# A change to a kernel

A Trainium2 kernel in raw Bass for eight cores. Each change is traced through the code before it is run; then its result is given, and at the end why.

## The inputs

From the reference program:

~~~python
kernel_name = 'mk_macaron_d1_jaxref_r4_f9b17d'
~~~

The reference program's inputs, by name, type and shape, before any split over the cores:

~~~text
L0_attn_x: float32 [4, 512, 512]
L0_attn_Wq: float32 [2048, 512]
L0_attn_Wk: float32 [2048, 512]
L0_attn_Wv: float32 [2048, 512]
L0_attn_Wa: float32 [2048, 512]
L0_attn_ba: float32 [2048]
L0_attn_Wb: float32 [16, 512]
L0_attn_bb: float32 [16]
L0_attn_qconv_w: float32 [2048, 4]
L0_attn_qconv_b: float32 [2048]
L0_attn_kconv_w: float32 [2048, 4]
L0_attn_kconv_b: float32 [2048]
L0_attn_vconv_w: float32 [2048, 4]
L0_attn_vconv_b: float32 [2048]
L0_attn_Wg: float32 [2048, 512]
L0_attn_Wo: float32 [512, 2048]
L0_attn_ln_w: float32 [128]
L0_attn_ln_b: float32 [128]
L0_ffn_lut: float32 [16]
L0_ffn_gate_idx: int32 [1376, 512]
L0_ffn_up_idx: int32 [1376, 512]
L0_ffn_down_idx: int32 [512, 1376]
~~~

## The kernel

This version passes the check below. Parts that the changes do not touch are left out, as marked.

~~~python
from contextlib import ExitStack
import concourse.bass as bass
from concourse import mybir
F32 = mybir.dt.float32
F32R = mybir.dt.float32r
BF16 = mybir.dt.bfloat16
I32 = mybir.dt.int32
U8 = mybir.dt.uint8
U16 = mybir.dt.uint16
ALU = mybir.AluOpType
ACT = mybir.ActivationFunctionType
CORES = 8
P = 128
B, T, HID = 4, 512, 512
H, D, K = 16, 128, 4
N = H
INTER, LUT = 1376, 16
KH = HID // P
OT = (INTER + P - 1) // P
OLAST = INTER - (OT - 1) * P
TT = T // P
EPS = 1e-5
TL = T * B // CORES
TO = TL // P
SUP, BLK = 32, 8
# ... lines 26 to 30 left out
GU_AT = [2 * KH * P * o for o in range(OT)]
# ... lines 32 to 38 left out
def after(eng, sem, n):
    if n > 0:
        eng.wait_ge(sem, n)
# ... lines 42 to 53 left out
def identity_step(pool, ident, sem):
    pool.memset(ident[:, :], 0.0).then_inc(sem, 1)
    pool.wait_ge(sem, 1)
    pool.affine_select(out=ident[:, :], in_=ident[:, :], compare_op=ALU.not_equal, fill=1.0, base=0,
                       pattern=[[-1, P]], channel_multiplier=1).then_inc(sem, 1)
def row_stats(dve, x, n, st, mv, ve, stats):
# ... lines 60 to 65 left out
    dve.tensor_scalar(ve[:, :], mv[:, :, 1], EPS, None, ALU.add).then_inc(stats, 1)
# ... lines 67 to 74 left out
def quantised_ffn(nc, xt, ident, x, lut, idx_d, gu_d, wd_d, W, w, w_in):
    with ExitStack() as ctx:
# ... lines 77 to 94 left out
        half = s_.sb("half", [P, TT])
# ... lines 96 to 170 left out
        def _(pool):
            identity_step(pool, ident, consts_done)
            pool.memset(half[:, :], -0.5).then_inc(consts_done, 1)
# ... lines 174 to 177 left out
            pool.tensor_tensor(rstd[:, :], ve[:, :], half[:, :], ALU.pow).then_inc(rstd_done, 1)
        @block.tensor
        def _(pe):
            pe.wait_ge(consts_done, 2)
            pe.wait_ge(xn_done, TT)
            for k in range(KH):
                for t in range(TT):
                    last = pe.transpose(po[k][:, t * P:(t + 1) * P], xn[:, t, k * P:(k + 1) * P], ident[:, :])
                last.then_inc(tp_done, 1)
            pe.wait_ge(tp_free, KH)
            for o in range(OT):
                m = rows(o)
                pe.wait_ge(look, STEP * (o + 1))
                for mat, (bank, sem) in enumerate(((pg, gate_done), (pu, up_done))):
                    after(pe, sil_done if mat == 0 else h_done, o)
                    for k in range(KH):
                        last = pe.matmul(bank[0:m, :], weight(o, mat, k), xnT[:, k, :], start=(k == 0), stop=(k == KH - 1))
                    last.then_inc(sem, 1)
            for p in range(OT, PIECES):
                pe.wait_ge(look, STEP * (p + 1))
                first = 2 * (p - OT)
                pe.wait_ge(h_done, min(first + 2, OT))
                for t in range(TT):
                    for a in range(first, min(first + 2, OT)):
                        m = rows(a)
                        last = pe.matmul(po[t][:, :], hT[0:m, a, t * P:(t + 1) * P],
                                         lev[p % 2][0:m, 0, (a - first) * HID:(a - first + 1) * HID],
# ... lines 205 to 207 left out
        def _(act):
# ... lines 209 to 244 left out
            for p in range(PIECES):
# ... lines 246 to 251 left out
                if p == 0:
                    for k in range(KH):
                        act.wait_ge(tp_done, k + 1)
                        act.activation(xnT[:, k, :], po[k][:, :], ACT.Copy).then_inc(tp_free, 1)
# ... lines 256 to 259 left out
        def _(dve):
# ... lines 261 to 312 left out
            for t in range(TT):
                dve.wait_ge(o_done, TT * (WP - 1) + t + 1)
                dve.scalar_tensor_tensor(xt[:, t, :], po[t][:, :], 0.5, xt[:, t, :], ALU.mult, ALU.add).then_inc(y_done, 1)
MATS = "kvqag"
BACK = K // 2 * 2
def projections(nc, xt, ident, w, w_in, x1, live, k_d, v_d, a_d, q_d, g_d, b_d, gk_d, gq_d, W, cw_d, ba, Wb, bb):
    with ExitStack() as ctx:
# ... lines 320 to 338 left out
        FT, QT, BT = T // P, TL // P, P // BLK
        same = s_.sb("same", [P, BT, BLK])
# ... lines 341 to 348 left out
        half = s_.sb("half", [P, TT])
# ... lines 350 to 379 left out
        def _(sp):
# ... lines 381 to 390 left out
            for i in range(H // HC):
                hs = slice(i * HC, (i + 1) * HC)
# ... lines 393 to 411 left out
        def _(pool):
            pool.memset(half[:, :], -0.5).then_inc(consts_done, 1)
            pool.wait_ge(consts_done, 1)
            pool.wait_ge(stats, 2 * TT + 1)
            pool.tensor_tensor(rstd[:, :], ve[:, :], half[:, :], ALU.pow).then_inc(rstd_done, 1)
# ... lines 417 to 430 left out
        def _(pe):
            pe.wait_ge(xn_done, TT)
            for k in range(KH):
                after(pe, tp_free, k - 1)
                for t in range(TT):
                    last = pe.transpose(tp[k % 2][:, t * P:(t + 1) * P], xn[:, t, k * P:(k + 1) * P], ident[:, :])
# ... lines 437 to 442 left out
            def gram(h):
# ... lines 444 to 447 left out
                for f in range(FT):
# ... lines 449 to 451 left out
                    else:
                        both = kqh.rearrange("p (i c) t -> p i c t", c=QSUP)[:, 1:3, 4 * (f - QT):4 * (f - QT) + 4, :]
                        bank = tp[0][:, QT * P:] if f == FT - QT else tp[1][:, 0:QT * P]
                        last = pe.matmul(bank, own, both, start=True, stop=True)
# ... lines 456 to 458 left out
            for n, (h, m) in enumerate(UNITS):
# ... lines 460 to 472 left out
                if n == 0:
                    pe.wait_ge(b_done, 2)
                    for f in range(FT):
                        last = pe.transpose(tp[1][:, f * N:(f + 1) * N], be[:, 1, f * P:(f + 1) * P], ident[0:H, 0:H])
# ... lines 477 to 483 left out
        def _(act):
# ... lines 485 to 487 left out
            def split_w(n):
# ... lines 489 to 491 left out
                act.activation(wh[h % 2][:, i, :, :], w[h % 2][:, i, :, :], ACT.Copy).then_inc(wh_done, 1)
            for n in range(M):
                split_w(n)
            for k in range(KH):
                act.wait_ge(tp_done, k + 1)
                act.activation(xh[:, k, :], tp[k % 2][:, :], ACT.Copy).then_inc(xh_done, 1)
                act.activation(xnT[:, k, :], tp[k % 2][:, :], ACT.Copy).then_inc(tp_free, 1)
# ... lines 499 to 504 left out
            for n, (h, m) in enumerate(UNITS):
# ... lines 506 to 526 left out
                if m == "a":
                    act.wait_ge(silu_done, conv_no(M * h) + 1)
                    after(act, gram_mm, h - 1)
                    act.activation(kc[h % 2][:, :].rearrange("p (c t) -> p c t", t=SUP), res_of(h, "k"), ACT.Copy).then_inc(kc_done, 1)
                if n == 0:
                    act.wait_ge(nbT_mm, 1)
                    act.activation(nbT[:, :, :].rearrange("p f n -> p (f n)"), tp[1][:, 0:FT * N], ACT.Copy).then_inc(nbT_done, 1)
# ... lines 534 to 536 left out
        def _(dve):
# ... lines 538 to 548 left out
            dve.tensor_scalar(be[:, 1, :], be[:, 0, :], -1.0 / D, None, ALU.mult).then_inc(b_done, 1)
# ... lines 550 to 561 left out
            def blocks_of(h):
                dve.wait_ge(gram_cut, 2 * h + 2)
                for out, chunks in ((gk[:, 0:FT - QT + 1, h, :], gm[:, 0:FT - QT + 1, :]), (gk[:, FT - 1:, h, :], gm[:, FT:FT + 1, :]),
                                    (gq[:, :, h, :], gm[:, FT - 1::QT, :])):
                    ins = dve.tensor_reduce(out, chunks.rearrange("p f (b t) -> p f t b", t=BLK), mybir.AxisListType.X, ALU.add)
                ins.then_inc(gram_done, 1)
            for n, (h, m) in enumerate(UNITS):
                if m not in "kvq":
                    if m == "a":
                        silu(n - 1)
                    elif h:
# ... lines 573 to 580 left out
                for j in range(1, K):
                    if j > 1:
                        dve.wait_ge(taps, (K - 2) * c + j - 1)
                    ins = dve.scalar_tensor_tensor(yt[:, j:wdt], p[:, 0:wdt - j], cw[:, h, i, K - 1 - j:K - j], yt[:, j:wdt],
                                                   ALU.mult, ALU.add)
# ... lines 586 to 593 left out
def scan(nc, k_d, v_d, a_d, q_d, b_d, gk_d, gq_d, o, al_d):
    with ExitStack() as ctx:
        s_ = Space(nc, ctx, "sc")
        GR = 2
        HG = N // GR
        HEADS = [slice(g * HG, (g + 1) * HG) for g in range(GR)]
        TILE = P // SUP
        TG = HG // TILE
        CB = HG * BLK
        two = lambda name, shape: [s_.sb(f"{name}{u}", shape) for u in range(2)]
# ... lines 604 to 611 left out
        HB = BLK // 2
# ... lines 613 to 621 left out
        W = two("W", [P, NB - 1, HG, BLK])
        WF = two("WF", [P, HG, SUP])
        wS = two("wS", [CB, D])
        wF = two("wF", [P, TG, D])
        X = [s_.sb(f"X{g}", [CB, NB - 1, 2, HG * (SUP - BLK)]) for g in range(GR)]
        kx = s_.sb("kx", [P, NB, N, BLK])
        XF = [s_.sb(f"XF{g}", [P, TG, 2, TILE * SUP]) for g in range(GR)]
        kS = two("kS", [P, GR * TG, D])
        S = two("S", [P, HG, D])
        aT = s_.sb("aT", [N, D])
        Ab = s_.sb("Ab", [P, N, D])
        ident = s_.sb("ident", [P, P])
        busy = s_.sb("busy", [P, 512], BF16)
        mask = s_.sb("mask", [CB, HG])
        mask_t = s_.sb("mask_t", [P, TILE])
        pU = s_.ps("pU")
        pZ = s_.ps("pZ", GR)
        pC = s_.ps("pC", GR)
        pX = s_.ps("pX")
        pT = s_.ps("pT")
        pW = s_.ps("pW")
        sem, sems = s_.sem, s_.sems
        consts, cleared = sem("consts"), sem("cleared")
        CONSTS, CLEARED = 8, 13
        in_done, v_in, gq_in = sems("in_done", 2), sems("v_in", 2), sems("gq_in", 2)
        g_in = sem("g_in")
        kb_done, r_done, dp_step, de_done = (sem(x) for x in ("kb_done", "r_done", "dp_step", "de_done"))
        f_done, n_step = sem("f_done"), sem("n_step")
        x_mm, x_out, kx_done = (sem(x) for x in ("x_mm", "x_out", "kx_done"))
        t_mm, t_out, al_st, al_ld = (sem(x) for x in ("t_mm", "t_out", "al_st", "al_ld"))
        dq_done = sem("dq_done")
        z_mm, w_mm, w_out, c_mm, u_mm = (sems(x, GR) for x in ("z_mm", "w_mm", "w_out", "c_mm", "u_mm"))
        chain, w_done, wf_done, zf, z_add = (sems(x, GR) for x in ("chain", "w_done", "wf_done", "zf", "z_add"))
        r_out = sems("r_out", GR)
        s_dec, s_sum, os_done = (sems(x, GR) for x in ("s_dec", "s_sum", "os_done"))
        om_done, o_step = sem("om_done"), sem("o_step")
        block = ctx.enter_context(nc.Block())
        def is_q(c):
            return c >= QSUP
        def nq(c):
            return max(0, c - QSUP)
        def loads(c):
            return 16 * sum(4 if is_q(i) else 3 for i in range(c % 2, c + 1, 2))
        def blocks(ap):
            return ap.rearrange("p n (j t) -> p j n t", j=NB)
        CH = 9
        CHAIN = NB * CH
# ... lines 669 to 675 stand in the diff
        kt_no = lambda c, g: g if c == 0 else al_no(c - 1) + 1 + g
        wf_no = lambda c, g: al_no(c) + 1 + GR + g
        def x_no(c, p):
            return p if c == 0 else XS + XALL * (c - 1) + p + min(p // 2, GR)
        def xf_no(c, g):
            return x_no(c + 1, 2 * g + 1) + 1
        def pc(g, c, j):
            c, rem = (c, SUP - (j + 1) * BLK) if j < NB - 1 else (c + 1, SUP)
            w = (1 + is_q(c)) * HG * rem
            return pC[g][:, 0:w].rearrange("p (i n t) -> p i n t", i=1 + is_q(c), n=HG)
        def incoming(g, c, j):
            return pc(g, c, j - 1) if j else pc(g, c - 1, NB - 1)
# ... lines 688 to 700 stand in the diff
        def keys(eng, c):
            u = c % 2
            eng.wait_ge(in_done[u], loads(c))
            if c >= 2:
                eng.wait_ge(x_mm, x_no(c - 2, XS - 1) + 1)
                if c >= 3:
                    eng.wait_ge(x_mm, xf_no(c - 3, GR - 1) + 1)
                for g in range(GR):
                    after(eng, z_mm[g], c - 2)
            eng.tensor_tensor(kbq[u][:, 0, :, :], k[u][:, :, :], b[u][:, 1, :, :], ALU.mult).then_inc(kb_done, 1)
        @block.sync
        def _(sp):
            def load(c):
                u = c % 2
                if c >= 2:
                    sp.wait_ge(kb_done, c - 1)
                    sp.wait_ge(dp_step, DP * (c - 1))
                    sp.wait_ge(r_done, c - 1)
                    sp.wait_ge(kx_done, c - 1)
                    sp.wait_ge(x_mm, xf_no(c - 2, GR - 1) + 1)
                    sp.wait_ge(t_mm, kt_no(c - 2, GR - 1) + 1)
                    if is_q(c - 2):
                        for g in range(GR):
                            sp.wait_ge(z_mm[g], c - 1)
                for dst, src in ((k, k_d), (a, a_d)):
                    sp.dma_start(dst[u][:, :, :], src[:, c]).then_inc(in_done[u], 16)
                sp.dma_start(b[u][:, :, :, :], b_d[c:c + 1].broadcast_to([P, 2, N, SUP])).then_inc(in_done[u], 16)
                if is_q(c):
                    sp.dma_start(kbq[u][:, 1, :, :], q_d[:, c - QSUP]).then_inc(in_done[u], 16)
            def load_grams(c):
                after(sp, f_done, c)
                after(sp, n_step, 12 * (c - 1) + 6)
                for j in range(NB):
                    src = gk_d[c:c + 1, j, 1:].rearrange("c t n s -> c t (n s)").broadcast_to([P, BLK - 1, N * BLK])
                    sp.dma_start(Gr[:, :, j, :, :].rearrange("p t n s -> p t (n s)"), src).then_inc(g_in, 16)
            def load_values(c):
                u = c % 2
                if c >= 2:
                    for g in range(GR):
                        sp.wait_ge(chain[g], CHAIN * (c - 1))
                    after(sp, om_done, BLK * nq(c - 1))
                sp.dma_start(r[u][:, :, :], v_d[:, c]).then_inc(v_in[u], 16)
            def load_queries(c):
                u = c % 2
                after(sp, o_step, BLK * nq(c - 1))
                sp.dma_start(Gq[u][:, :, :, :, :], gq_d[c - QSUP:c - QSUP + 1].broadcast_to([P, NB, BLK, N, BLK])).then_inc(gq_in[u], 16)
# ... lines 747 to 749 left out
            for c in range(NSUP):
                if c < LAST:
                    load(c + 1)
                if c < LAST - 1:
# ... lines 754 to 756 left out
                    for g in range(GR):
                        after(sp, s_dec[g], c)
                    sp.dma_start(Ab[:, :, :], al_d[c:c + 1].broadcast_to([P, N, D])).then_inc(al_ld, 16)
                if c < LAST:
# ... lines 761 to 765 left out
        def _(pool):
            identity_step(pool, ident, consts)
# ... lines 768 to 776 left out
            pool.affine_select(out=mask_t[:, :], in_=mask_t[:, :], compare_op=ALU.is_ge, fill=0.0, base=0,
                               pattern=[[-SUP, TILE]], channel_multiplier=1).then_inc(consts, 1)
            pool.wait_ge(consts, 7)
            pool.affine_select(out=mask_t[:, :], in_=mask_t[:, :], compare_op=ALU.is_ge, fill=0.0, base=SUP - 1,
                               pattern=[[SUP, TILE]], channel_multiplier=-1).then_inc(consts, 1)
            pool.wait_ge(consts, CONSTS)
            pool.wait_ge(cleared, CLEARED)
            def decays(c):
                u = c % 2
                if c >= 2:
                    for g in range(GR):
# ... lines 788 to 810 left out
            def solve_rows(c):
                u = c % 2
                pool.wait_ge(g_in, 16 * NB * (c + 1))
                pool.wait_ge(dp_step, DP * (c + 1))
                if c >= 2:
                    for g in range(GR):
                        pool.wait_ge(chain[g], CHAIN * (c - 1))
                n = 12 * c
                dec = Dp[:, :, :, :, :].rearrange("p j n s t -> p (j n) s t")
                gram = Gr[:, :, :, :, :].rearrange("p t j n s -> p t (j n) s")
                for h in range(2):
                    kn = KN[u][:, h, :, :, :, :].rearrange("p j n t s -> p (j n) t s")
                    for t in range(1, HB):
                        at = HB * h + t
                        pool.tensor_tensor(kn[:, :, t, 0:t], gram[:, at - 1, :, HB * h:at], dec[:, :, HB * h:at, at], ALU.mult).then_inc(n_step, 1)
                pool.tensor_tensor(KF[u][:, :, :, :, :].rearrange("p j n t s -> p (j n) t s"),
                                   gram[:, HB - 1:, :, 0:HB].rearrange("p t n s -> p n t s"),
                                   dec[:, :, 0:HB, HB:BLK].rearrange("p n s t -> p n t s"), ALU.mult).then_inc(f_done, 1)
                f = KN[u][:, :, :, :, :, :].rearrange("p h j n t s -> p (h j n) (t s)")
                pool.wait_ge(n_step, n + 6)
                pool.tensor_tensor(pq[:, :, 0:2], f[:, :, 9:15:5], f[:, :, 4:10:5], ALU.mult).then_inc(n_step, 1)
                pool.tensor_tensor(pq[:, :, 2:3], f[:, :, 14:15], f[:, :, 8:9], ALU.mult).then_inc(n_step, 1)
                pool.wait_ge(n_step, n + 8)
                pool.tensor_tensor(f[:, :, 8:14:5], f[:, :, 8:14:5], pq[:, :, 0:2], ALU.add).then_inc(n_step, 1)
                pool.tensor_tensor(f[:, :, 12:13], f[:, :, 12:13], pq[:, :, 2:3], ALU.add).then_inc(n_step, 1)
                pool.wait_ge(n_step, n + 10)
                pool.tensor_tensor(pq[:, :, 2:3], f[:, :, 13:14], f[:, :, 4:5], ALU.mult).then_inc(n_step, 1)
                pool.wait_ge(n_step, n + 11)
                pool.tensor_tensor(f[:, :, 12:13], f[:, :, 12:13], pq[:, :, 2:3], ALU.add).then_inc(n_step, 1)
            def q_pairs(c):
                u = c % 2
                pool.wait_ge(gq_in[u], 16 * (nq(c) // 2 + 1))
                for s in range(BLK):
                    f = Gq[u][:, :, s, :, s:]
                    pool.tensor_tensor(f, f, Dp[:, :, :, s, s + 1:], ALU.mult).then_inc(dq_done, 1)
            def o_mult(c):
                u = c % 2
                pool.wait_ge(dq_done, BLK * nq(c + 1))
                for lo, hi in ((0, NB),) if c < LAST else ((0, NB - 1), (NB - 1, NB)):
                    for g in range(GR):
                        pool.wait_ge(r_out[g], NB * nq(c) + hi)
                    for s in range(BLK):
                        f = Gq[u][:, lo:hi, s, :, s:]
                        e = blocks(r[u][:, :, :])[:, lo:hi, :, s:s + 1]
                        ins = pool.tensor_tensor(f, f, e.broadcast_to([P, hi - lo, N, BLK - s]), ALU.mult)
                        if hi == NB:
                            ins.then_inc(om_done, 1)
            def state_decay(c, g):
                pool.wait_ge(al_ld, 16 * (c + 1))
                pool.wait_ge(z_mm[g], c + 1)
                after(pool, s_sum[g], ROWS * c)
                pool.tensor_tensor(S[g][:, :, :], S[g][:, :, :], Ab[:, HEADS[g], :], ALU.mult).then_inc(s_dec[g], 1)
            decays(0)
            solve_rows(0)
            pool.wait_ge(kb_done, 1)
            keys(pool, 1)
            for c in range(NSUP):
                if c and is_q(c - 1):
                    o_mult(c - 1)
                if c < LAST:
                    decays(c + 1)
                    solve_rows(c + 1)
                if c < LAST - 1:
                    state_decay(c, 0)
                    state_decay(c, 1)
                if c < LAST and is_q(c + 1):
                    q_pairs(c + 1)
                if c + 2 < NSUP:
                    keys(pool, c + 2)
            o_mult(LAST)
        @block.tensor
        def _(pe):
            def turn(no, srcs):
                after(pe, t_out, no)
                for i, src in enumerate(srcs):
                    rows_ = src.shape[1]
                    last = pe.transpose(pT[0:rows_, i * D:(i + 1) * D], src, ident[:, :])
                last.then_inc(t_mm, 1)
            def tiles(t, first):
                return [t[:, first + TILE * i:first + TILE * (i + 1), :].rearrange("p n t -> p (n t)") for i in range(TG)]
            def k_tiles(c, g):
                pe.wait_ge(in_done[c % 2], loads(c))
                turn(kt_no(c, g), tiles(k[c % 2], g * HG))
            def decay_rows(c):
                pe.wait_ge(dp_step, DP * (c + 1))
                turn(al_no(c), [suf[c % 2][:, 0, :]])
            def cross(c, j, g):
                u, rem = c % 2, SUP - (j + 1) * BLK
                if j == 0 and g == 0:
                    pe.wait_ge(kx_done, c + 1)
                    pe.wait_ge(kb_done, c + 1)
                    pe.wait_ge(in_done[u], loads(c))
                after(pe, x_out, x_no(c, GR * j + g))
                for i in range(1 + is_q(c)):
                    last = pe.matmul(pX[0:CB, i * HG * rem:(i + 1) * HG * rem], kx[:, j, HEADS[g], :].rearrange("p n t -> p (n t)"),
                                     kbq[u][:, i, HEADS[g], (j + 1) * BLK:], start=True, stop=True)
                last.then_inc(x_mm, 1)
            def cross_super(c, g):
                Q = 1 + is_q(c + 1)
                after(pe, x_out, xf_no(c, g))
                for t in range(TG):
                    hs = slice(g * HG + t * TILE, g * HG + (t + 1) * TILE)
                    for i in range(Q):
                        at = (t * Q + i) * P
                        last = pe.matmul(pX[:, at:at + P], k[c % 2][:, hs, :].rearrange("p n t -> p (n t)"),
                                         kbq[(c + 1) % 2][:, i, hs, :], start=True, stop=True)
                last.then_inc(x_mm, 1)
            def z_start(c, g):
                u = c % 2
                pe.wait_ge(kb_done, c + 1)
                pe.wait_ge(in_done[u], loads(c))
                after(pe, s_sum[1], ROWS * (c - 2) + ROWS)
                if c >= 2:
                    pe.wait_ge(zf[g], NB * (c - 1))
                for n in range(HG):
                    last = pe.matmul(zbank(g)[:, 0:1 + is_q(c), n, :], S[g][:, n, :],
                                     kbq[u][:, 0:1 + is_q(c), g * HG + n, :], start=True, stop=True)
                last.then_inc(z_mm[g], 1)
            def turn_w(c, g, j):
                n = NB * c + j
                pe.wait_ge(w_done[g], (NB - 1) * c + j + 1)
                pe.wait_ge(zf[g], n + 1)
                if is_q(c):
                    pe.wait_ge(os_done[g], NB * nq(c) + j + 1)
                    pe.wait_ge(r_out[g], NB * nq(c) + j + 1)
                pe.transpose(pC[g][0:CB, 0:D], W[g][:, j, :, :].rearrange("p n t -> p (n t)"), ident[:, :]).then_inc(w_mm[g], 1)
            def correct(c, g, j):
                pe.wait_ge(x_out, x_no(c, GR * j + g) + 1)
                pe.wait_ge(w_out[g], (NB - 1) * c + j + 1)
                w = (1 + is_q(c)) * HG * (SUP - (j + 1) * BLK)
                pe.matmul(pC[g][:, 0:w], wS[g][:, :], X[g][:, j, :, :].rearrange("p i x -> p (i x)")[:, 0:w],
                          start=True, stop=True).then_inc(c_mm[g], 1)
            def correct_super(c, g):
                Q = 1 + is_q(c + 1)
                pe.wait_ge(wf_done[g], WFS * (c + 1))
                turn(wf_no(c, g), tiles(WF[g], 0))
                if is_q(c):
                    pe.wait_ge(os_done[g], NB * nq(c + 1))
                    pe.wait_ge(r_out[g], NB * nq(c + 1))
                pe.wait_ge(x_out, xf_no(c, g) + 1)
                pe.wait_ge(t_out, wf_no(c, g) + 1)
                for t in range(TG):
                    last = pe.matmul(pc(g, c, NB - 1)[:, :, t * TILE:(t + 1) * TILE, :], wF[g][:, t, :], XF[g][:, t, 0:Q, :],
# ... lines 954 to 973 stand in the diff
                    pe.matmul(pW[:, :], busy[:, 0:P], busy[:, :], start=True, stop=True)
            pe.wait_ge(consts, CONSTS)
            pe.wait_ge(cleared, CLEARED)
            stay_busy(FILL_START)
            for g in range(GR):
                k_tiles(0, g)
            for p in range(XS):
                cross(0, p // GR, p % GR)
                stay_busy(FILL_CROSS)
            for c in range(NSUP):
                more = c < LAST
                for p in range(XALL if more else XS):
                    j, g = p // GR, p % GR
                    if j < NB - 1:
                        turn_w(c, g, j)
                    else:
                        correct_super(c, g)
                    if j < NB - 1 and more:
                        cross(c + 1, j, g)
                    if j < NB - 1:
                        correct(c, g, j)
                    if p == 0 and more:
                        decay_rows(c)
                    for u in updates(c, p):
                        update(*u)
                    if more and p in (3, 5):
                        z_start(c + 1, p // 4)
                    if more and p in (4, 5):
                        k_tiles(c + 1, p - 4)
                    if more and p in (1, 3):
                        cross_super(c, p // 2)
                    stay_busy((FILLQ if is_q(c) else FILLS)[p])
        @block.scalar
        def _(act):
            def ends(c):
                u = c % 2
                act.wait_ge(dp_step, DP * c + BLK)
                for g in range(GR):
                    after(act, wf_done[g], WFS * (c - 1))
                act.activation(DE[u][:, :, :, :], Dp[:, :, :, :, BLK], ACT.Copy).then_inc(de_done, 1)
            def turn(no, dst, n=TG, lanes=P):
                act.wait_ge(t_mm, no + 1)
                act.activation(dst, pT[0:lanes, 0:n * D], ACT.Copy).then_inc(t_out, 1)
            def copy_k(c, g):
                after(act, u_mm[g], ROWS * (c - 1))
                turn(kt_no(c, g), kS[c % 2][:, g * TG:(g + 1) * TG, :].rearrange("p t d -> p (t d)"))
            def copy_decays(c):
                after(act, al_st, 16 * c)
                turn(al_no(c), aT[:, :], 1, N)
            def order_k(c):
                act.wait_ge(in_done[c % 2], loads(c))
                if c:
                    act.wait_ge(x_mm, x_no(c - 1, XS - 1) + 1)
                act.activation(kx[:, :, :, :], blocks(k[c % 2][:, :, :]), ACT.Copy).then_inc(kx_done, 1)
            def masked(dst, src, mask_, ins_of):
                for n in range(mask_.shape[1]):
                    ins = act.activation(dst[..., n, :], src[..., n, :], ACT.Copy, scale=mask_[:, n:n + 1])
                ins.then_inc(ins_of, 1)
            def x_mask(c, j, g):
                Q, rem = 1 + is_q(c), SUP - (j + 1) * BLK
                w = Q * HG * rem
                act.wait_ge(x_mm, x_no(c, GR * j + g) + 1)
                after(act, c_mm[g], NB * (c - 1) + j + 1)
                split = lambda ap: ap.rearrange("p (i n t) -> p i n t", i=Q, n=HG)
                masked(split(X[g][:, j, :, :].rearrange("p i x -> p (i x)")[:, 0:w]), split(pX[0:CB, 0:w]), mask, x_out)
            def xf_mask(c, g):
                Q = 1 + is_q(c + 1)
                act.wait_ge(x_mm, xf_no(c, g) + 1)
# ... lines 1042 to 1050 stand in the diff
            for g in range(GR):
                copy_k(0, g)
            ends(0)
            for p in range(XS):
                x_mask(0, p // GR, p % GR)
            for c in range(NSUP):
                more = c < LAST
                if more:
                    order_k(c + 1)
                for p in range(XALL if more else XS):
                    j, g = p // GR, p % GR
                    if j < NB - 1:
                        act.wait_ge(w_mm[g], (NB - 1) * c + j + 1)
                        after(act, c_mm[g], NB * c + j)
                        act.activation(wS[g][:, :], pC[g][0:CB, 0:D], ACT.Copy).then_inc(w_out[g], 1)
                    else:
                        after(act, u_mm[g], ROWS * c)
                        turn(wf_no(c, g), wF[g][:, :, :].rearrange("p t d -> p (t d)"))
                    if j < NB - 1 and more:
# ... lines 1070 to 1077 stand in the diff
                        xf_mask(c, p // 2)
                    if more and p == XS:
                        ends(c + 1)
        @block.vector
        def _(dve):
            def at(c, j):
                return CHAIN * c + CH * j
            def begin(c, g, j):
                u, n, Q = c % 2, at(c, j), is_q(c)
                rb, rp = r[u][:, HEADS[g], j * BLK:(j + 1) * BLK], solved(g, c, j)
                if j == 0 and g == 0:
                    dve.wait_ge(dp_step, DP * (c + 1))
                    dve.wait_ge(r_done, c + 1)
                src, zc = z0[:, :, :], incoming(g, c, j)
                if c or j:
                    m = NB * c + j
                    dve.wait_ge(c_mm[g], m)
                    dve.wait_ge(zf[g], m)
                    dve.tensor_tensor(zc, zt[g][:, 0:1 + Q, :, j * BLK:], zc, ALU.add).then_inc(z_add[g], 1)
                    dve.wait_ge(z_add[g], m)
                    src = rp
                after(dve, chain[g], n)
                dve.tensor_tensor(rp, src, D0[u][:, j, HEADS[g], 0:BLK], ALU.mult).then_inc(chain[g], 1)
                dve.wait_ge(chain[g], n + 1)
                dve.tensor_tensor(rp, rb, rp, ALU.add).then_inc(chain[g], 1)
                if Q:
                    dve.tensor_tensor(o[:, nq(c), HEADS[g], j * BLK:(j + 1) * BLK], zc[:, 1, :, 0:BLK], D0[u][:, j, HEADS[g], 1:],
                                      ALU.mult).then_inc(os_done[g], 1)
            def mult(c, g, j, i):
                u, n = c % 2, at(c, j) + 2 + (0, 2, 5)[i]
                f = KF[u][:, j, HEADS[g]] if i == 1 else KN[u][:, i // 2, j, HEADS[g]]
                x = solved(g, c, j)[:, :, HB * (i // 2):HB * (i // 2) + HB]
                if j == 0 and i == 0:
                    dve.wait_ge(f_done, c + 1)
                    dve.wait_ge(n_step, 12 * (c + 1))
                dve.wait_ge(chain[g], n)
                dve.tensor_tensor(tmp[g][:, :, :, :], f, mid(x, 2, HB), ALU.mult).then_inc(chain[g], 1)
            def total(c, g, j, i):
                n = at(c, j) + 3 + (0, 2, 5)[i]
                x = solved(g, c, j)
                dst = (x[:, :, 0:HB], red[g][:, :, :], x[:, :, HB:])[i]
                dve.wait_ge(chain[g], n)
                dve.tensor_reduce(dst, tmp[g][:, :, :, :], mybir.AxisListType.X, ALU.add).then_inc(chain[g], 1)
            def lower(c, g, j):
                x = solved(g, c, j)[:, :, HB:]
                dve.wait_ge(chain[g], at(c, j) + 6)
                dve.tensor_tensor(x, red[g][:, :, :], x, ALU.add).then_inc(chain[g], 1)
            def finish(c, g, j):
                u = c % 2
                src, dec = solved(g, c, j), DE[u][:, j, HEADS[g], :]
                if j == 0:
                    dve.wait_ge(de_done, c + 1)
                dve.wait_ge(chain[g], at(c, j + 1))
                if is_q(c):
                    dve.tensor_copy(r[u][:, HEADS[g], j * BLK:(j + 1) * BLK], src).then_inc(r_out[g], 1)
                if j == NB - 1 and c == LAST:
                    return
                if j < NB - 1:
                    after(dve, w_mm[g], (NB - 1) * (c - 1) + j + 1)
                    after(dve, wf_done[g], WFS * c)
                    dve.tensor_tensor(W[g][:, j, :, :], dec, src, ALU.mult).then_inc(w_done[g], 1)
                else:
                    dve.tensor_tensor(WF[g][:, :, j * BLK:], dec, src, ALU.mult).then_inc(wf_done[g], 1)
            def carry(c, g, j):
                Q = is_q(c)
                rem = SUP - (j + 1) * BLK
                A = mid(mid(D0[c % 2][:, j, HEADS[g], BLK], 2, rem), 1, 1 + Q)
                zn = zt[g][:, 0:1 + Q, :, (j + 1) * BLK:]
                if c or j:
                    dve.tensor_tensor(zn, A, incoming(g, c, j)[:, :, :, BLK:], ALU.mult).then_inc(zf[g], 1)
                else:
                    dve.memset(zn, 0.0).then_inc(zf[g], 1)
            def carry_super(c, g):
                Q = is_q(c + 1)
                A = mid(mid(suf[c % 2][:, 0, HEADS[g]], 2, SUP), 1, 1 + Q)
                dve.wait_ge(z_mm[g], c + 1)
                dve.wait_ge(z_add[g], NB * c + NB - 1)
                dve.tensor_tensor(zt[g][:, 0:1 + Q, :, :], zbank(g)[:, 0:1 + Q], A, ALU.mult).then_inc(zf[g], 1)
            def to_end(c, g):
                dve.wait_ge(w_done[g], (NB - 1) * (c + 1))
                after(dve, t_mm, wf_no(c - 1, g) + 1 if c else 0)
                dst = WF[g][:, :, 0:SUP - BLK].rearrange("p n (j s) -> p j n s", s=BLK)
                dve.tensor_tensor(dst, W[g][:, :, :, :], mid(suf[c % 2][:, 1:NB, HEADS[g]], 3, BLK), ALU.mult).then_inc(wf_done[g], 1)
            def o_add(c, s):
                u = c % 2
                ov = blocks(o[:, nq(c), :, :])[:, :, :, s:]
                if s == 0:
                    for g in range(GR):
                        dve.wait_ge(os_done[g], NB * nq(c + 1))
# ... lines 1167 to 1172 stand in the diff
            for u in range(2):
                dve.memset(KN[u][:, :, :, :, :, :], 0.0).then_inc(cleared, 1)
                dve.memset(D0[u][:, :, :, 0:1], 1.0).then_inc(cleared, 1)
                dve.memset(suf[u][:, :, :], 1.0).then_inc(cleared, 1)
                dve.memset(S[u][:, :, :], 0.0).then_inc(cleared, 1)
            dve.wait_ge(cleared, CLEARED - 2)
            for u in range(2):
                dve.memset(KN[u][:, :, :, :, :, :].rearrange("p h j n t s -> p (h j n) (t s)")[:, :, ::HB + 1], 1.0).then_inc(cleared, 1)
            dve.wait_ge(cleared, CLEARED)
            keys(dve, 0)
            def spare(c):
                w = {}
                def put(cond, key, fn, *args):
# ... lines 1186 to 1191 stand in the diff
                put(more, (3, "second", 2), carry_super, c, 1)
                for i in range(BLK):
                    put(c > 0 and is_q(c - 1), (1 + i // 4, "second", 1 + i % 4), o_add, c - 1, i)
                return w
            for c in range(NSUP):
                more = c < LAST
                work = spare(c)
                def between(*key):
                    for fn, args in work.get(key, ()):
                        fn(*args)
                for j in range(NB):
                    begin(c, 0, j)
                    mult(c, 0, j, 0)
                    if j < NB - 1:
                        carry(c, 0, j)
                    total(c, 0, j, 0)
                    between(j, "first", 2)
                    mult(c, 0, j, 1)
                    between(j, "first", 4)
                    begin(c, 1, j)
                    total(c, 0, j, 1)
                    mult(c, 1, j, 0)
                    lower(c, 0, j)
                    total(c, 1, j, 0)
                    mult(c, 0, j, 2)
                    mult(c, 1, j, 1)
                    total(c, 0, j, 2)
                    total(c, 1, j, 1)
                    finish(c, 0, j)
                    lower(c, 1, j)
                    if j < NB - 1:
                        carry(c, 1, j)
                    between(j, "second", 0)
                    between(j, "second", 1)
                    mult(c, 1, j, 2)
                    between(j, "second", 2)
                    between(j, "second", 3)
                    total(c, 1, j, 2)
                    between(j, "second", 4)
                    finish(c, 1, j)
            for s in range(BLK):
                o_add(LAST, s)
def out_ffn(nc, o, g_d, x1, out, Wo, lnw_d, lnb_d, gu_d, wd_d):
    with ExitStack() as ctx:
        s_ = Space(nc, ctx, "ou")
        C = TL // SUP
        wo = s_.sb("wo", [P, H, HID])
# ... lines 1239 to 1244 left out
        COLS = N * SUP // P
# ... lines 1246 to 1257 left out
        half = s_.sb("half", [P, 1])
        rstd = s_.sb("rstd", [P, TO])
        ident = s_.sb("ident", [P, P])
# ... lines 1261 to 1293 left out
        def _(pool):
            identity_step(pool, ident, consts_done)
            pool.memset(half[:, :], -0.5).then_inc(consts_done, 1)
            pool.memset(avg[:, :], 1.0 / D).then_inc(consts_done, 1)
            pool.memset(busy[:, :], 1.0).then_inc(consts_done, 1)
            pool.wait_ge(consts_done, 5)
            for i in range(2):
                pool.wait_ge(e_done, i + 1)
                h = slice(i * C // 2 * COLS, (i + 1) * C // 2 * COLS)
                pool.tensor_tensor(rs[:, h], ve[:, h], half[:, :].broadcast_to([P, C // 2 * COLS]), ALU.pow).then_inc(r_done, 1)
            for t in range(TO):
                pool.wait_ge(stats, 3 * t + 3)
                pool.tensor_tensor(rstd[:, t:t + 1], va[:, t:t + 1], half[:, :], ALU.pow).then_inc(rstd_done, 1)
        @block.tensor
        def _(pe):
            def stay_busy(n, bank):
                for _ in range(n):
                    pe.matmul(bank[:, :], busy[:, 0:P], busy[:, :], start=True, stop=True)
# ... lines 1312 to 1314 left out
            def var(c):
                pe.wait_ge(sq_done, c + 1)
                for i in range(COLS):
                    at = c * COLS + i
                    last = pe.matmul(pr[:, at:at + 1], flat(sq[c % R][:, :, :])[:, i * P:(i + 1) * P], avg[:, 0:1],
                                     start=True, stop=True)
                last.then_inc(v_done, 1)
            def spread(c):
                pe.wait_ge(r_done, 1 + c // (C // 2))
                after(pe, n_done, c - 1)
                for i in range(COLS):
                    at = c * COLS + i
                    last = pe.matmul(pv[c % 2][:, i * P:(i + 1) * P], rs[:, at:at + 1].broadcast_to([P, P]), ident[:, :],
# ... lines 1328 to 1349 left out
            for k in range(KH):
                after(pe, tp_free, k - 1)
                for t in range(TO):
                    last = pe.transpose((pt, pr)[k % 2][:, t * P:(t + 1) * P], xn[:, t, k * P:(k + 1) * P], ident[:, :])
# ... lines 1354 to 1356 left out
            for a in range(OT):
                m = rows(a)
                after(pe, h_done, a - 1)
                for mat, (bank, s) in enumerate(((pm, gate_done), (pv, up_done))):
                    for k in range(KH):
                        at = GU_AT[a] + (mat * KH + k) * m
                        last = pe.matmul(bank[a % 2][0:m, 0:TL], gu[:, at:at + m], xnT[:, k, :], start=(k == 0), stop=(k == KH - 1))
# ... lines 1364 to 1372 left out
        def _(act):
# ... lines 1374 to 1385 left out
            for k in range(KH):
                act.wait_ge(tp_done, k + 1)
                act.activation(xnT[:, k, :], (pt, pr)[k % 2][:, 0:TL], ACT.Copy).then_inc(tp_free, 1)
# ... lines 1389 to 1394 left out
        def _(dve):
# ... lines 1396 to 1406 left out
            for c in range(C):
                centre(c)
                if c % (C // 2) == C // 2 - 1:
                    dve.wait_ge(v_done, c + 1)
                    h = slice((c + 1 - C // 2) * COLS, (c + 1) * COLS)
                    dve.tensor_scalar(ve[:, h], pr[:, h], EPS * D, None, ALU.add).then_inc(e_done, 1)
# ... lines 1413 to 1419 left out
            for t in range(TO):
                dve.wait_ge(p_done, t + 1)
                dve.tensor_tensor(x[:, t, :], x[:, t, :], po[t][:, :], ALU.add).then_inc(x2_done, 1)
# ... lines 1423 to 1427 left out
                dve.tensor_scalar(va[:, t:t + 1], mv[:, t, 1:2], EPS, None, ALU.add).then_inc(stats, 1)
# ... lines 1429 to 1436 left out
            for t in range(TO):
                dve.wait_ge(o_done, t + 1)
                dve.scalar_tensor_tensor(x[:, t, :], po[t][:, :], 0.5, x[:, t, :], ALU.mult, ALU.add).then_inc(y_done, 1)
def program(nc, t):
# ... lines 1441 to 1445 left out
    b_d, al_d = scratch("b_d", [NSUP, 2, N, SUP]), scratch("al_d", [NSUP, N, D])
    gk_d, gq_d = scratch("gk_d", [NSUP, NB, BLK, N, BLK]), scratch("gq_d", [NSUP - QSUP, NB, BLK, N, BLK])
    with ExitStack() as ctx:
        s_ = Space(nc, ctx, "ab")
        xt, ident = s_.sb("xt", [P, TT, HID]), s_.sb("ident", [P, P])
        w, w_in = [s_.sb(f"w{j}", [P, len(MATS), KH, P]) for j in range(2)], s_.sems("w_in", 2)
        quantised_ffn(nc, xt, ident, t["x"], t["lut"], t["idx"], gu_d, wd_d, t["W"], w, w_in)
        projections(nc, xt, ident, w, w_in, x1, t["live"], k_d, v_d, a_d, q_d, g_d, b_d, gk_d, gq_d,
# ... lines 1454 to 1457 left out
def kernel(**inputs):
# ... lines 1459 to 1466 left out
    per_head = lambda W: W.reshape(H, D, KH, P).transpose(0, 3, 2, 1)
    conv = np.stack([np.concatenate([g[n + "conv_w"], g[n + "conv_b"][:, None]], axis=1).reshape(H, D, K + 1) for n in "kvq"], axis=2)
    shared = {
        "lut": g["lut"], "idx": np.concatenate(pieces, axis=1),
        "W": np.stack([per_head(g["W" + m]) for m in MATS], axis=2),
        "conv": conv.transpose(1, 0, 2, 3), "ba": g["ba"].reshape(H, D).T, "Wb": g["Wb"].T, "bb": g["bb"],
        "Wo": g["Wo"].T.reshape(H, D, HID).transpose(1, 0, 2), "ln_w": g["ln_w"], "ln_b": g["ln_b"],
# ... lines 1474 to 1476 left out
    for c in range(CORES):
        b, half = divmod(c, T // TL)
        pad = T - TL * (half + 1)
# ... lines 1480 to 1488 left out
~~~

## The check

Each version is built for the chip and then run in the instruction-level simulator with its race detector on. The run must end, and the outputs must be finite and agree with the reference within bounds. A version can fail by a data race, a semaphore race, a deadlock, NaN or inf, wrong values, a read of memory that it has not written, or a refusal by the build. The simulator fills memory that was never written with NaN and refuses most reads of bytes that still belong to an earlier tile. The race detector takes semaphore waits and drains, with what follows from them, as order. Queue order serves between TensorE's matmuls and transposes, except in the row-tile case below; on another engine it does not order a compute instruction's write after an earlier compute instruction's read, whatever the distance. It also counts as data races, when nothing orders them, two engines on one PSUM bank and 32-partition quadrant, reads included; two matmuls from different row tiles of one tiling mode into one bank and quadrant; and two Pool instructions in which different Q7 cores both read or both write the same 16 partitions, the cores being counted from each operand's start partition. A wait on an engine's compute instruction covers its earlier compute instructions. Most reads of SBUF or PSUM bytes last written under another tensor's name are refused, padding included.

## Change 1, to the kernel above

~~~diff
--- before.py
+++ after.py
@@ -669,7 +669,7 @@
         DP = BLK + NB
         XS = GR * (NB - 1)
         XALL = XS + GR
-        ROWS = TILE
+        ROWS = TILE // 2
         WFS = 2
         LAST = NSUP - 1
         al_no = lambda c: GR + (2 * GR + 1) * c
@@ -688,13 +688,12 @@
         def solved(g, c, j):
             return incoming(g, c, j)[:, 0, :, 0:BLK]
         def u_bank(g, i):
-            bank = (pU if i % 2 else pZ[0]) if g == 0 else pZ[1 - i % 2]
-            return bank[:, 0:TG * D]
+            return (pU, pZ[0], pZ[1], pU)[2 * g + i][:, :]
         def zbank(g):
             return pZ[g][:, :].rearrange("p (i n t) -> p i n t", i=2, t=SUP)
         FILL_START, FILL_CROSS = 8, 3
         FILLS, FILLQ = (4, 4, 4, 4, 4, 4, 2, 8), (3, 3, 3, 3, 3, 3, 2, 6)
-        UPDATES = {6: ((0, 0), (0, 1), (0, 2)), 7: ((0, 3), (1, 0)), 0: ((1, 1),), 1: ((1, 2),), 2: ((1, 3),)}
+        UPDATES = {6: ((0, 0),), 7: ((0, 1),), 0: ((1, 0),), 1: ((1, 1),)}
         def updates(c, p):
             of = c if p >= XS else c - 1
             return [(of, i, r_) for i, r_ in UPDATES.get(p, ()) if 0 <= of < LAST - 1]
@@ -954,20 +953,16 @@
                                      start=True, stop=True)
                 last.then_inc(c_mm[g], 1)
             def update(c, g, i):
-                if i == 0:
+                if g == i:
+                    after(pe, s_sum[1 - g], ROWS * (c + g) - g)
+                else:
                     pe.wait_ge(zf[g], NB * (c + 1))
-                elif g == 0 and i == 1:
-                    after(pe, s_sum[0], ROWS * c)
-                elif i == 1:
-                    pe.wait_ge(s_sum[0], ROWS * c + 3)
-                else:
-                    pe.wait_ge(s_sum[g], ROWS * c + i - 1)
-                at = slice(SUP * i, SUP * (i + 1))
-                pe.wait_ge(s_dec[g], c + 1)
-                pe.matmul(u_bank(g, i), ident[:, :], S[g][:, i::TILE, :], start=True, stop=False)
-                for t in range(TG):
-                    last = pe.matmul(u_bank(g, i)[:, t * D:(t + 1) * D], kS[c % 2][at, g * TG + t, :], wF[g][at, t, :],
-                                     start=False, stop=(t == TG - 1))
+                for n in range(2 * i, 2 * i + 2):
+                    at = slice(SUP * n, SUP * (n + 1))
+                    for t in range(TG):
+                        to = (n - 2 * i) * TG + t
+                        last = pe.matmul(u_bank(g, i)[:, to * D:(to + 1) * D], kS[c % 2][at, g * TG + t, :], wF[g][at, t, :],
+                                         start=True, stop=True)
                 last.then_inc(u_mm[g], 1)
             def stay_busy(n):
                 for _ in range(n):
@@ -1042,9 +1037,6 @@
                 after(act, c_mm[g], NB * c)
                 masked(XF[g][:, :, 0:Q, :].rearrange("p t i (n s) -> p t i n s", n=TILE),
                        pX[:, 0:TG * Q * P].rearrange("p (t i n s) -> p t i n s", t=TG, i=Q, n=TILE), mask_t, x_out)
-            def copy_state(c, g, i):
-                act.wait_ge(u_mm[g], ROWS * c + i + 1)
-                act.activation(S[g][:, i::TILE, :], u_bank(g, i).rearrange("p (t d) -> p t d", d=D), ACT.Copy).then_inc(s_sum[g], 1)
             act.wait_ge(consts, CONSTS)
             act.wait_ge(cleared, CLEARED)
             order_k(0)
@@ -1070,8 +1062,6 @@
                         x_mask(c + 1, j, g)
                     if p == 0 and more:
                         copy_decays(c)
-                    for u in updates(c, p):
-                        copy_state(*u)
                     if more and p in (4, 5):
                         copy_k(c + 1, p - 4)
                     if more and p in (1, 3):
@@ -1167,6 +1157,12 @@
                 dve.wait_ge(om_done, BLK * nq(c) + s + 1)
                 after(dve, o_step, BLK * nq(c) + s)
                 dve.tensor_tensor(ov, ov, Gq[u][:, :, s, :, s:], ALU.add).then_inc(o_step, 1)
+            def add_update(c, g, i):
+                dve.wait_ge(s_dec[g], c + 1)
+                dve.wait_ge(u_mm[g], ROWS * c + i + 1)
+                part = S[g][:, :, :].rearrange("p (t n) d -> p n t d", n=TILE)[:, 2 * i:2 * i + 2]
+                new = u_bank(g, i).rearrange("p (n t d) -> p n t d", n=2, d=D)
+                dve.tensor_tensor(part, new, part, ALU.add).then_inc(s_sum[g], 1)
             dve.memset(busy[:, :], 1.0).then_inc(cleared, 1)
             dve.memset(z0[:, :, :], 0.0).then_inc(cleared, 1)
             dve.memset(Dp[:, :, :, :, :].rearrange("p j n s t -> p (j n) (s t)")[:, :, 1::BLK + 2], 1.0).then_inc(cleared, 1)
@@ -1186,6 +1182,11 @@
                     if cond:
                         w.setdefault(key, []).append((fn, args))
                 more = c < LAST
+                if 0 <= c - 1 < LAST - 1:
+                    put(True, (0, "first", 4), add_update, c - 1, 0, 0)
+                    put(True, (0, "second", 2), add_update, c - 1, 0, 1)
+                    put(True, (1, "first", 4), add_update, c - 1, 1, 0)
+                    put(True, (1, "second", 4), add_update, c - 1, 1, 1)
                 put(more, (3, "first", 2), to_end, c, 0)
                 put(more, (3, "first", 4), carry_super, c, 0)
                 put(more, (3, "second", 0), to_end, c, 1)
~~~

### Trace

1. Diff hunks in order.
 - `ROWS = TILE // 2`: increments of `u_mm[g]` and `s_sum[g]` per super-block go from 4 to 2.
 - `u_bank`: (0,0) is pU, (0,1) is pZ[0], (1,0) is pZ[1], (1,1) is pU, each a whole bank of 512 fp32. `UPDATES` now has one update at each of p=6, 7, 0, 1.
 - `update`: new waits, the identity matmul of S is gone, and each call loops over two values of n, all matmuls with `start=True, stop=True`.
 - Scalar engine: `copy_state` and its call are removed.
 - Vector engine: `add_update` is new. It reads `u_bank` and S, writes S and increments `s_sum[g]`.
 - `spare`: four `add_update` placements are added, for c-1, at j=0 and j=1.

2. Shapes. SUP=32 and P=128 give TILE=4; N=16 and GR=2 give HG=8 and TG=2; D=128. In `update`, `to` runs over 0..3, so the columns written are 0:512, exactly one bank, and each matmul writes 128 columns. In `add_update`, `u_bank` seen as "p (n t d)" is [128,2,2,128]. S as "(t n) d -> n t d" cut at 2i:2i+2 is also [128,2,2,128]. Head 4t+n sits in tile t at partitions 32n..32n+31, which is the slice `at`. The arithmetic therefore maps correctly. The Vector add has one PSUM tensor input, which is legal, and its output is in SBUF.

3. Does dropping the identity matmul lose S? No. `dve.tensor_tensor(part, new, part, ALU.add)` adds the decayed S in SBUF. `dve.wait_ge(s_dec[g], c + 1)` places it after Pool's decay of super-block c, and that decay waits on `z_mm[g]` >= c+1, so the `z_start(c+1, g)` reads of S are finished first.

4. Who frees each bank?
 - `update(c,0,0)` into pU waits s_sum[1] >= 2c. Its last reader is add_update(c-1,1,1), the 2c-th increment, so that closes.
 - `update(c,0,1)` into pZ[0] waits zf[0] >= 4(c+1), which is `carry_super(c,0)`, the Vector read of zbank(0).
 - `update(c,1,0)` into pZ[1] waits zf[1] >= 4(c+1) in the same way.
 - `update(c,1,1)` into pU waits s_sum[0] >= 2(c+1)-1, which is add_update(c,0,0), the reader of pU.
 For c=0 the values are: none, 4, 4, 1. For c=3: 6, 16, 16, 7. The engine-to-engine handovers are ordered.

5. z_start after the updates. In iteration c, `z_start(c+1, g)` at p=3 or 5 waits s_sum[1] >= ROWS*(c-1)+ROWS = 2c. That is add_update(c-1,1,1), the last of the four on the Vector engine, and a wait on it covers the earlier ones. Both pZ banks have been read and S holds everything through c-1. For c=0 the count is 0, and S is the cleared zero covered by the wait on `cleared`. This is sound.

6. Can it deadlock? Take iteration c=1 on the Vector engine.
 - (0,"first",4) needs u_mm[0] >= 1, from PE at p=6 of iteration 0. That needs wf_done[0] >= 2, produced by `finish(0,0,3)`, already issued.
 - (0,"second",2) needs p=7 of iteration 0, whose wf_done[1] comes from `finish(0,1,3)`, also earlier.
 - (1,"first",4) needs update(0,1,0) at p=0 of iteration 1, behind `turn_w(1,0,0)`. That needs w_done from `finish(1,0,0)`, which precedes j=1.
 - (1,"second",4) needs p=1, behind `turn_w(1,1,0)`, supplied by `finish(1,1,0)`, and s_sum[0] >= 1, already given.
 - s_dec[g] >= 1 comes from Pool's iteration 0, waiting on z_mm >= 1 from PE at p=3 and 5 of iteration 0, not on these adds.
 No cycle appears. A middle c repeats it with larger counts. At the end, c-1 <= LAST-2 matches `0 <= of < LAST - 1` on PE.

7. Waits belonging to the removed copy. ACT's reuse of wF waits u_mm[g] >= 2c, meaning all updates through c-1. `copy_k(c,g)` waits 2(c-1), meaning updates through c-2, the last users of that kS slot. Pool's `state_decay` waits s_sum[g] >= 2c. All scale with ROWS and remain complete. `al_ld` is reloaded on s_dec, which is untouched.

8. Neighbours inside `update`. The loop is `for n in range(2 * i, 2 * i + 2)` with `at = slice(SUP * n, SUP * (n + 1))`. For g=0, i=0 it issues:
 - n=0: lhsT kS[0:32], rhs wF[0:32], into pU columns 0:128 and 128:256;
 - n=1: lhsT kS[32:64], rhs wF[32:64], into pU columns 256:384 and 384:512.
 For i=1 the slices are 64:96 and 96:128. K=32 at start partition 0 is row tile 0, and at 32 it is row tile 32: one tiling mode, different row tiles. M is D=128, so every matmul writes all four quadrants of the same 2 KiB bank.

9. Does anything order n=0's matmuls before n=1's? The first waits precede the loop, and `last.then_inc(u_mm[g], 1)` follows it. Nothing between the two n values waits or increments. Queue order does not serve here: the Trainium skill's PSUM page says different row tiles may not access one bank at the same time, that software must synchronise them, and that two TensorE writes from different row tiles of one mode into one bank and quadrant raise a collision. Disjoint columns do not help, because the rule goes by bank and quadrant.

10. Did the removed form have this exposure? It used one row tile per call, `at = slice(SUP * i, SUP * (i + 1))`. Its next user of the same bank, i+2, was separated by a wait on `s_sum[g]` at the intervening copy. The identity matmul used all 128 rows, a different tiling mode. The change puts two row tiles into one bank with no separation, so the pair is new.

11. Is there also a has_written fault? Each matmul is its own `start=True, stop=True` group on separate columns. A later start clears bits but not data, and nothing accumulates afterwards. Values would be right if the accesses were apart.

12. Weighing. Algebra, counts, bank handovers and progress all hold. The one fault is the unsynchronised pair of row tiles in one bank and quadrant. It is present at the first `update(0,0,0)` on every schedule and repeats in all four updates. The forecast is a data race of the PSUM-bank kind, met before any wrong value.

Verdict before the run: it fails with a data race (chance of passing: 4 in 100).

### Result

The version failed with a data race.

~~~text
PsumBankConflict: PSUM bank conflict (core 0): PE WRITE(sc_pU0) and the earlier PE WRITE(sc_pU0) both use PSUM bank 0, partitions 0-31, and nothing orders them: the earlier instruction is PE instruction #1305 and engine PE is only synchronized with PE instructions through #1301. PSUM collision: two Tensor Engine matmuls from different row tiles (stationary operands at SBUF partitions 0 and 32, tiling mode 32x128) write the same PSUM bank quadrant (partitions 0-127 and 0-127) without ordering. The PE array runs different row tiles of one tiling mode concurrently; on trn2 this is NRT error 1004 (PSUM_COLLISION) at 4 or more fp32 columns per matmul and silently wrong sums at 1-2 columns.
Prior Instruction I-5844 :  PE Matmult out=[dt.float32@sc_pU0_set+128:[[512, 128], [1, 128]]] in=[dt.float32@sc_wF0_set+128:[[256, 32], [1, 128]], dt.float32@sc_kS0_set+128:[[512, 32], [1, 128]]] start_tensor_calc=True stop_tensor_calc=True tile_size=(32, 128) tile_position=(0, 0) 
Current Instruction I-5845 :  PE Matmult out=[dt.float32@sc_pU0_set+256:[[512, 128], [1, 128]]] in=[dt.float32@sc_wF0_set+8192:[[256, 32], [1, 128]], dt.float32@sc_kS0_set+16384:[[512, 32], [1, 128]]] start_tensor_calc=True stop_tensor_calc=True tile_size=(32, 128) tile_position=(32, 0) 
~~~

## Trying a fix

Steps 8 and 9 found this fault: I-5844 at tile_position (0, 0) is n=0, t=1, and I-5845 at (32, 0) is n=1, t=0, both in sc_pU0. A wait must separate the two n passes; one added semaphore leaves every u_mm count alone.

~~~diff
--- before.py
+++ after.py
@@ -648,4 +648,5 @@
         kb_done, r_done, dp_step, de_done = (sem(x) for x in ("kb_done", "r_done", "dp_step", "de_done"))
         f_done, n_step = sem("f_done"), sem("n_step")
+        u_half = sem("u_half")
         x_mm, x_out, kx_done = (sem(x) for x in ("x_mm", "x_out", "kx_done"))
         t_mm, t_out, al_st, al_ld = (sem(x) for x in ("t_mm", "t_out", "al_st", "al_ld"))
@@ -959,4 +960,7 @@
                     pe.wait_ge(zf[g], NB * (c + 1))
                 for n in range(2 * i, 2 * i + 2):
+                    if n > 2 * i:
+                        last.then_inc(u_half, 1)
+                        pe.wait_ge(u_half, GR * ROWS * c + ROWS * g + i + 1)
                     at = slice(SUP * n, SUP * (n + 1))
                     for t in range(TG):
~~~

The last matmul of the first row tile raises u_half, and PE waits for it before the second row tile. Calls run (0,0), (0,1), (1,0), (1,1) for each c, so the counts are 4c+1 to 4c+4 without a gap. Between calls the s_sum waits still part users of pU. The new risks are a miscount, which would deadlock, and one more semaphore. A fault hidden so far in add_update or the bank handovers remains possible, but the recount finds none. Chance of passing: 88 in 100.

The patched version passed the check.

The pass confirms that a PE wait between the two n passes cures the fault and that the counts 4c+1 to 4c+4 close; the patched version was not run on a chip. It gives up the overlap of the two row tiles in each call. The forecast's "a miscount, which would deadlock" is too wide: too low a count would let the race through. All four calls share the mended loop.

## Why change 1 failed

The Trainium skill's PSUM page gives the deciding rule: two TensorE writes from different row tiles of one tiling mode into one bank and quadrant raise a collision, and software must synchronise them. By that page, a chip raises error 1004 at 4 or more fp32 columns per matmul; here there are 128. Before the change, each call used one row tile, and the bank's next use waited on `s_sum` from the copy of the earlier one.

The trace in hindsight. The forecast was right, and by the real cause. Steps 8 and 9 decided it and hold. The recounts hold too: 6, 16, 16, 7 for c=3 in step 4, and 2c for `z_start(c+1, g)` in step 5. The value 16 uses NB=4, whose defining line is left out. Step 10 is inexact in one place, though its conclusion holds: `i+2` was the next user of the bank only for i=0 and i=1. After (0,2), pZ[0] went to (1,1), which waited on `s_sum[0]`, and the later users also came after `s_sum` waits.

The failing run stopped at the race. The patched version keeps the handovers of steps 4, 5 and 7, the progress argument of step 6 and the separate groups of step 11, and its pass agrees with them in the simulator. It tests none of them alone.

To carry over. When a change brings together matmuls that use fewer than 128 rows and whose operands start at different partitions, check that any two from different row tiles of one tiling mode that write the same PSUM bank and quadrant have a completion wait or an explicit drain between them; disjoint columns and TensorE queue order do not serve.
